# A change to a kernel

A Trainium2 kernel in raw Bass. Each change is traced through the code before it is run; then its result is given, and at the end why.

## The inputs

From the reference program:

~~~python
kernel_name = 'mk_recurrent_d4_jaxref_r8_51d1ce'
~~~

The reference program's inputs, by name, type and shape:

~~~text
L0_attn_x: float32 [16, 256, 128]
L0_attn_mask: bool [256, 256]
L0_attn_Wq: float32 [128, 128]
L0_attn_Wk: float32 [128, 128]
L0_attn_Wv: float32 [128, 128]
L0_attn_Wout: float32 [128, 128]
L0_ffn_Win: float32 [128, 64]
L0_ffn_bin_: float32 [64]
L0_ffn_W1: float32 [64, 16]
L0_ffn_b1: float32 [64, 16]
L0_ffn_W2: float32 [64, 16]
L0_ffn_b2: float32 [64]
L0_ffn_Wout: float32 [64, 128]
L0_ffn_bout: float32 [128]
L1_attn_W_q: float32 [128, 128]
L1_attn_b_q: float32 [128]
L1_attn_W_k: float32 [128, 128]
L1_attn_b_k: float32 [128]
L1_attn_W_v: float32 [128, 128]
L1_attn_b_v: float32 [128]
L1_attn_W_o: float32 [128, 128]
L1_attn_b_o: float32 [128]
L1_ffn_Ws: float32 [8, 128]
L1_ffn_bs: float32 [8]
L1_ffn_W1: float32 [8, 128, 128]
L1_ffn_b1: float32 [8, 128]
L1_ffn_W2: float32 [8, 128, 128]
L1_ffn_b2: float32 [8, 128]
L2_attn_ln_g: float32 [128]
L2_attn_ln_b: float32 [128]
L2_attn_W_in: float32 [128, 512]
L2_attn_conv_w: float32 [256, 1, 4]
L2_attn_conv_b: float32 [256]
L2_attn_W_xp: float32 [256, 40]
L2_attn_W_dt: float32 [8, 256]
L2_attn_dt_bias: float32 [256]
L2_attn_A_log: float32 [256, 16]
L2_attn_D_skip: float32 [256]
L2_attn_W_out: float32 [256, 128]
L2_ffn_Wr: float32 [128, 16]
L2_ffn_br: float32 [16]
L2_ffn_W1: float32 [16, 128, 512]
L2_ffn_b1: float32 [16, 512]
L2_ffn_W2: float32 [16, 512, 128]
L2_ffn_b2: float32 [16, 128]
L3_attn_Wq: float32 [128, 128]
L3_attn_bq: float32 [128]
L3_attn_Wk: float32 [128, 128]
L3_attn_bk: float32 [128]
L3_attn_Wv: float32 [128, 128]
L3_attn_bv: float32 [128]
L3_attn_Wg: float32 [128, 1]
L3_attn_bg: float32 [1]
L3_ffn_wqkv: float32 [2, 128, 1536]
L3_ffn_q_scale: float32 [2, 64]
L3_ffn_k_scale: float32 [2, 64]
L3_ffn_wo: float32 [2, 512, 128]
L3_ffn_ln_g: float32 [2, 128]
L3_ffn_ln_b: float32 [2, 128]
L3_ffn_w1: float32 [2, 128, 682]
L3_ffn_b1: float32 [2, 682]
L3_ffn_w2: float32 [2, 341, 128]
L3_ffn_b2: float32 [2, 128]
~~~

## The kernel

This version passes the check below. Parts that the changes do not touch are left out, as marked.

~~~python
import concourse.bass as bass
from concourse import mybir
from contextlib import ExitStack
from collections import namedtuple
import numpy as np
F32 = mybir.dt.float32
BF16 = mybir.dt.bfloat16
ALU = mybir.AluOpType
ACT = mybir.ActivationFunctionType
AX = mybir.AxisListType
D = 128
SEQ = 256
# ... lines 13 to 15 left out
NH, DH = 16, 8
# ... lines 17 to 19 left out
DI, NS, DTR, TAPS = 256, 16, 8, 4
# ... lines 21 to 27 left out
DEPTH, LH, LD, WIN = 2, 8, 64, 64
# ... lines 29 to 52 left out
W2 = [("g", 1), ("b", 1), ("win", 2 * 2 * 128), ("conv", TAPS * DI), ("cb", 2), ("xp", 2 * 96), ("dt", DI),
# ... lines 54 to 59 left out
    at, _ = columns(parts)
    return record(**{n: tensor[:, a:a + w] for n, (a, w) in at.items()})
class Link:
    def __init__(self, eng, sem):
        self.eng, self.sem, self.n = eng, sem, 0
    def __call__(self, ins):
        self.n += 1
        ins.then_inc(self.sem, 1)
        self.eng.wait_ge(self.sem, self.n)
        return ins
def semaphores(nc, ctx, names):
    return record(**{n: ctx.enter_context(nc.semaphore(n)) for n in names.split()})
def buffers(nc, ctx, tag, **shapes):
    return record(**{n: ctx.enter_context(nc.sbuf_tensor(f"{tag}_{n}", [128, *s[:-1]] if s[-1] is BF16 else [128, *s],
                                                                  BF16 if s[-1] is BF16 else F32))
                              for n, s in shapes.items()})
def clear(nc, s, soft=None):
    if soft is not None:
        for x in soft:
            nc.gpsimd.dma_reset(range(x.num, x.num + 1))
    nums = sorted({x.num for x in s})
    start = nums[0]
    for a, b in zip(nums, nums[1:] + [None]):
        if b != a + 1:
            nc.gpsimd.sem_clear(range(start, a + 1))
            start = b
    nc.all_engine_barrier(sem_only=True)
LN_SEMS = "ln_centred ln_square ln_var ln_rstd xn_ready "
GATE_SEMS = "gate_log gate_arg gate_sigmoid "
LINKS = "act_link dve_link pool_link "
HALVES = [(h, slice(h * T // 2, (h + 1) * T // 2)) for h in range(2)]
WARM = 8
FIRST_MAX = 11
NEXT_MAX = 6
# ... lines 94 to 99 stand in the diff
        nc.tensor.matmul(PB[:, bank, :], c.identb, c.windowb, start=True, stop=True)
def ln_tensor(nc, pe, s, c, src, PB, n=0):
    for h, half in HALVES:
        nc.tensor.matmul(PB[:, h, 0:T // 2], c.centre, src[:, half], start=True, stop=True).then_inc(s.ln_centred, 1)
    for h, half in HALVES:
        pe.wait_ge(s.ln_square, 2 * n + h + 1)
        nc.tensor.matmul(PB[:, 2 + h, 0:T // 2], c.mean, c.lnsq[:, half], start=True, stop=True).then_inc(s.ln_var, 1)
def ln_scalar(nc, act, s, c, PB, link, n=0):
    for h, half in HALVES:
        act.wait_ge(s.ln_centred, 2 * n + h + 1)
        nc.scalar.activation(c.lnsq[:, half], PB[:, h, 0:T // 2], ACT.Square).then_inc(s.ln_square, 1)
    for h, half in HALVES:
        act.wait_ge(s.ln_var, 2 * n + h + 1)
        link(nc.scalar.activation(c.lnr[:, half], PB[:, 2 + h, 0:T // 2], ACT.Ln, bias=c.eps))
        nc.scalar.activation(c.lnr[:, half], c.lnr[:, half], ACT.Exp, scale=-0.5).then_inc(s.ln_rstd, 1)
def ln_vector(nc, dve, s, c, dst, PB, link, n=0):
    for h, half in HALVES:
        dve.wait_ge(s.ln_rstd, 2 * n + h + 1)
        r, u = c.lnr[:, half], c.lnt[:, half]
        link(nc.vector.tensor_tensor(u, r, r, ALU.mult))
        link(nc.vector.scalar_tensor_tensor(out=u, in0=PB[:, 2 + h, 0:T // 2], scalar=c.eps, in1=u, op0=ALU.add, op1=ALU.mult))
        link(nc.vector.scalar_tensor_tensor(out=u, in0=u, scalar=-3.0, in1=r, op0=ALU.add, op1=ALU.mult))
        last = nc.vector.scalar_tensor_tensor(out=dst[:, half], in0=PB[:, h, 0:T // 2], scalar=-0.5, in1=u, op0=ALU.mult, op1=ALU.mult)
    return last
def divide(nc, dst, num, den, recip, tmp, link):
    link(nc.vector.tensor_tensor(tmp, den, recip, ALU.mult))
    link(nc.vector.scalar_tensor_tensor(out=tmp, in0=tmp, scalar=-2.0, in1=recip, op0=ALU.add, op1=ALU.mult))
    return nc.vector.scalar_tensor_tensor(out=dst, in0=num, scalar=-1.0, in1=tmp, op0=ALU.mult, op1=ALU.mult)
def gate_log(nc, s, c, link):
    for h, half in HALVES:
        link(nc.scalar.activation(c.ga[:, half], c.Y[:, half], ACT.Abs))
        link(nc.scalar.activation(c.ga[:, half], c.ga[:, half], ACT.Exp, scale=-1.0))
        nc.scalar.activation(c.ga[:, half], c.ga[:, half], ACT.Ln, bias=c.one).then_inc(s.gate_log, 1)
# ... lines 133 to 136 left out
def gate_scalar(nc, act, s, c, link, n=0):
# ... lines 138 to 141 left out
def gate_vector(nc, dve, s, c, link, n=0):
    gate_times(nc, c, link)
    gate_finish(nc, dve, s, c, link, n)
def gate_finish(nc, dve, s, c, link, n=0):
# ... lines 146 to 175 left out
def att_tensor(nc, pe, s, c, w, b, PB, w_out, masked, beside=None, ahead=None):
# ... lines 177 to 239 left out
    else:
        keep_warm(nc, c, PB, FIRST_MAX)
# ... lines 242 to 271 left out
def copy_query(nc, act, s, b, PB, a, bias):
    act.wait_ge(s.q_ready, a + 1)
    nc.scalar.activation(b.QP[:, a, :], PB[:, 5 * a, :], ACT.Identity, scale=float(DH) ** -0.5,
                         bias=0.0 if bias is None else bias[:, a:a + 1]).then_inc(s.q_copied, 1)
def copy_keys_scalar(nc, act, s, c, b, PB, kadd):
    act.wait_ge(s.k_ready, 2)
    for i in range(2):
        nc.scalar.activation(b.KP[:, 1, i, :], PB[:, 6, :], ACT.Identity, scale=c.kmask[:, i:i + 1],
                             bias=kadd[:, 2 + i:3 + i]).then_inc(s.k1_copied, 1)
# ... lines 281 to 285 left out
def copy_values(nc, dve, s, c, w, PB, masked):
    dve.wait_ge(s.v_ready, 1)
    for i in range(2):
        dst = c.VT[:, :, i::2, DH * i:DH * i + DH]
        src = PB[:, 4, :].rearrange("p (t h i d) -> p i t h d", t=TT, i=2, d=DH)[:, i]
        if masked:
            bias = w.bv.rearrange("p (h i d) -> p i h d", i=2, d=DH)[:, i].unsqueeze(1).broadcast_to([128, TT, NH // 2, DH])
            last = nc.vector.tensor_tensor(dst, src, bias, ALU.add)
# ... lines 294 to 296 left out
def att_scalar(nc, act, s, c, b, PB, link, beside=None, ahead=None):
# ... lines 298 to 308 left out
    def invert(a):
# ... lines 310 to 312 left out
        nc.scalar.activation(b.RG[:, a, :], b.LG[:], ACT.Exp, scale=-1.0).then_inc(s.recip_ready, 1)
# ... lines 314 to 334 left out
def att_vector(nc, dve, s, c, b, PB, link, masked, beside=None, pen=None, ahead=None):
# ... lines 336 to 377 left out
def layer0(nc, c, w, PB):
    with ExitStack() as ctx:
        s = semaphores(nc, ctx, L0_SEMS)
        b = att_buffers(nc, ctx, "l0", H=[8, T])
        with nc.Block() as block:
            @block.tensor
            def _(pe):
# ... lines 385 to 389 left out
                keep_warm(nc, c, PB)
                def ffn(part):
                    if part == 0:
                        nc.tensor.matmul(PB[:, 2, :], w.win, c.XN[:], start=True, stop=True).then_inc(s.in_ready, 1)
                    elif part == 1:
# ... lines 395 to 407 left out
            def _(act):
# ... lines 409 to 411 left out
                def hidden_layer(part):
                    for i in ((0, 2), (4, 6), ())[part]:
                        act.wait_ge(s.hid_vector, 4)
                        nc.scalar.activation(b.H[:, i, :], PB[:, 2, :], ACT.Relu, scale=w.w1c[:, i:i + 1],
                                             bias=w.b1c[:, i:i + 1]).then_inc(s.hid_scalar, 1)
# ... lines 417 to 445 left out
L1_SEMS = (LN_SEMS + LINKS + "q_ready qf_relu qf_ready kv_ready kv_biased kf_ready kvsum_ready "
           "kvsum_masked num_ready den_ready recip_ready ctx_scaled att_ready att_done ones_set "
           "logits_ready logits_shifted route_exp pmax_ready route_ready pmaxT_ready routeT_ready xp_ready "
           "routeT_copied keep_ready hid_ready hid_done ffn_ready y_ready count_ready count_taken yT_ready saved next_loaded ")
def layer1(nc, c, w, r, it, x, x_mid, s_mid, PB):
    with ExitStack() as ctx:
# ... lines 452 to 455 left out
        with nc.Block() as block:
            @block.tensor
            def _(pe):
                ln_tensor(nc, pe, s, c, c.X[:], PB)
                keep_warm(nc, c, PB)
# ... lines 461 to 505 left out
                for e in range(E1 + 1):
# ... lines 507 to 510 left out
                    if e < E1:
                        if e >= 2:
                            pe.wait_ge(s.hid_done, e - 1)
                        nc.tensor.matmul(PB[:, 4 + e % 2, :], w.w1[:, e * 128:(e + 1) * 128], b.XP[:], start=True, stop=False)
                        nc.tensor.matmul(PB[:, 4 + e % 2, :], c.identb[0:E1, e:e + 1].broadcast_to([E1, 128]), b.PEN[0:E1, :],
                                         start=False, stop=True).then_inc(s.hid_ready, 1)
                    if e:
                        pe.wait_ge(s.hid_done, e)
# ... lines 519 to 526 left out
            def _(act):
# ... lines 528 to 533 left out
                nc.scalar.activation(b.QF[:], PB[:, 1, :], ACT.Relu, bias=w.bq).then_inc(s.qf_relu, 1)
# ... lines 535 to 537 left out
                link(nc.scalar.activation(b.LG[:], PB[:, 7, :], ACT.Ln, bias=c.aeps))
                nc.scalar.activation(b.RG[:], b.LG[:], ACT.Exp, scale=-1.0).then_inc(s.recip_ready, 1)
                for e in range(E1):
# ... lines 541 to 543 left out
                    nc.scalar.activation(b.H[:, e % 2, :], PB[:, 4 + e % 2, :], ACT.Relu, bias=w.b1[:, e:e + 1]).then_inc(s.hid_done, 1)
# ... lines 545 to 611 left out
                                        c.decrow.unsqueeze(1).broadcast_to([128, NB, SEQ]), ALU.mult).then_inc(s.qf_ready, 1)
        clear(nc, s)
def place_tokens(nc, c, r, soft, tiles, x_mid, s_mid, y_mid):
    with ExitStack() as ctx:
        s = record(**semaphores(nc, ctx, "dve_link places_ready padded")._asdict(), scattered=soft.soft0)
        off = ctx.enter_context(nc.sbuf_tensor("off", [128, E1], F32))
        pos = ctx.enter_context(nc.sbuf_tensor("pos", [128, tiles], F32))
        idx = ctx.enter_context(nc.sbuf_tensor("idx", [128, tiles], mybir.dt.int32))
        with nc.Block() as block:
            @block.vector
            def _(dve):
                link = Link(dve, s.dve_link)
                link(nc.vector.memset(off[:, 0:1], 0.0))
                for e in range(1, E1):
                    link(nc.vector.tensor_tensor(off[:, e:e + 1], off[:, e - 1:e], r.base[:, e - 1:e], ALU.add))
                link(nc.vector.tensor_tensor(r.route[:], r.route[:], off[:].unsqueeze(1).broadcast_to([128, tiles, E1]), ALU.mult))
                link(nc.vector.tensor_reduce(pos[:], r.route[:], AX.X, ALU.add))
                nc.vector.tensor_tensor(idx[:], pos[:], r.rank[:], ALU.add).then_inc(s.places_ready, 1)
            @block.sync
            def _(sp):
                for n in range(2):
                    beyond = slice((tiles // TT + n) * 128, (tiles // TT + n + 1) * 128)
                    sp.dma_start(x_mid[beyond, :], c.X[:]).then_inc(s.padded, 16)
                    sp.dma_start(s_mid[beyond, :], c.S[:]).then_inc(s.padded, 16)
                sp.wait_ge(s.padded, 64)
            @block.gpsimd
            def _(pool):
                pool.wait_ge(s.places_ready, 1)
                for t in range(tiles):
                    pool.indirect_dma_start(out=y_mid, out_offset=bass.IndirectOffsetOnAxis(ap=idx[:, t:t + 1], axis=0),
                                            in_=r.y[:, t, :], in_offset=None).then_inc(s.scattered, 16)
                pool.wait_ge(s.scattered, 16 * tiles)
# ... lines 644 to 650 stand in the diff
PAIRS = DI // 16
RING = 4
PAIR0, WORK, SMALL, LANE, SUMS = 2, 5, 6, 7, 4
def per_sequence(x):
    return x.rearrange("p (s t) -> p s t", t=SEQ)
def head_buffers(nc, ctx):
    return buffers(nc, ctx, "l2", XN=[3, T], XM=[NB, TAPS - 1 + SEQ], XC=[2, 2, T], ZS=[2, 2, T], DL=[2, 2, T],
                   BC=[T], BT=[2, T], CT=[2, T], EE=[2, T], UU=[2, T])
def mix_semaphores(nc, ctx):
    return record(**{n: ctx.enter_context(nc.semaphore("mix_" + n)) for n in MIX_SEMS.split()})
def load_input(sp, s, b, xn_mid, k):
    sp.dma_start(b.XN[:, k % 3, :], xn_mid[k * 128:(k + 1) * 128, :]).then_inc((s.xn_loaded0, s.xn_loaded1, s.xn_loaded2)[k % 3], 16)
def head_tensor(nc, pe, s, c, w, b, PB, k, step, small=SMALL):
    p = k % 2
    XS, seq = b.XM[:, :, TAPS - 1:], per_sequence
    if step == 0:
        pe.wait_ge((s.xn_loaded0, s.xn_loaded1, s.xn_loaded2)[k % 3], 16 * (k // 3 + 1))
        if k:
            pe.wait_ge(s.c_copied, k)
        nc.tensor.matmul(PB[:, LANE, :], c.centre, b.XN[:, k % 3, :], start=True, stop=True).then_inc(s.ln_centred, 1)
    elif step == 1:
        pe.wait_ge(s.ln_square, k + 1)
        if k >= 2:
            pe.wait_ge(s.out_taken, SLOTS * (k - 1))
        nc.tensor.matmul(PB[:, small, :], c.mean, c.lnsq[:], start=True, stop=True).then_inc(s.ln_var, 1)
    elif step == 3 or step == 4:
        h = step - 3
        if h == 0:
            pe.wait_ge(s.xm_ready, k + 1)
        else:
            pe.wait_ge(s.z_copied, 2 * k + 1)
        nc.tensor.matmul(seq(PB[:, LANE, :]), w.win[:, (2 + h) * 128:(3 + h) * 128], XS, start=True, stop=True).then_inc(s.xz_ready, 1)
    elif step == 5 or step == 6:
        h = step - 5
        if h == 0:
            pe.wait_ge(s.z_copied, 2 * k + 2)
            if k == 0:
                pe.wait_ge(s.taps_ready, 1)
                pe.wait_ge(s.pads_set, 1)
        else:
            pe.wait_ge(s.x_copied, 2 * k + 1)
        for tap in range(TAPS):
            last = nc.tensor.matmul(seq(PB[:, LANE, :]), w.conv[:, tap * DI + h * 128:tap * DI + (h + 1) * 128], b.XM[:, :, tap:tap + SEQ],
                                    start=tap == 0, stop=tap == TAPS - 1)
        last.then_inc(s.conv_ready, 1)
    elif step == 8:
        pe.wait_ge(s.x_copied, 2 * k + 2)
        pe.wait_ge(s.silu_x, k + 1)
        for h in range(2):
            last = nc.tensor.matmul(PB[0:96, LANE, :], w.xp[:, h * 96:(h + 1) * 96], b.XC[:, p, h, :], start=h == 0, stop=h == 1)
        last.then_inc(s.xd_ready, 1)
    elif step == 9 or step == 10:
        h = step - 9
        if h == 0:
            pe.wait_ge(s.bc_copied, k + 1)
        else:
            pe.wait_ge(s.dt_raw, 2 * k + 1)
        nc.tensor.matmul(PB[:, LANE, :], w.dt[64:96, h * 128:(h + 1) * 128], b.BC[64:96, :], start=True, stop=True).then_inc(s.dt_ready, 1)
    elif step == 11:
        pe.wait_ge(s.dt_raw, 2 * k + 2)
        nc.tensor.matmul(PB[:, LANE, :], c.statesel[0:32, :], b.BC[0:32, :],
                         start=True, stop=True).then_inc(s.b_spread, 1)
    elif step == 12:
        pe.wait_ge(s.b_copied, k + 1)
        nc.tensor.matmul(PB[:, LANE, :], c.statesel[32:64, :], b.BC[32:64, :],
                         start=True, stop=True).then_inc(s.c_spread, 1)
def head_scalar(nc, act, s, c, w, b, PB, link, k, step, small=SMALL):
    p = k % 2
    if step == 0:
        act.wait_ge(s.ln_centred, k + 1)
        nc.scalar.activation(c.lnsq[:], PB[:, LANE, :], ACT.Square).then_inc(s.ln_square, 1)
    elif step == 1:
        act.wait_ge(s.ln_var, k + 1)
# ... lines 724 to 729 stand in the diff
            act.wait_ge(s.y_gated, 2 * (k - 1))
        act.wait_ge(s.xz_ready, 2 * k + h + 1)
        nc.scalar.activation(b.ZS[:, p, h, :], PB[:, LANE, :], ACT.Copy).then_inc(s.z_copied, 1)
    elif step == 5 or step == 6:
        h = step - 5
        if k >= 2 and h == 0:
            act.wait_ge(s.y_taken, 2 * (k - 1))
            act.wait_ge(s.drive_ready, k - 1)
        act.wait_ge(s.conv_ready, 2 * k + h + 1)
        nc.scalar.activation(b.XC[:, p, h, :], PB[:, LANE, :], ACT.Identity, bias=w.cb[:, h:h + 1]).then_inc(s.x_copied, 1)
    elif step == 7:
        act.wait_ge(s.z_copied, 2 * k + 2)
        act.wait_ge(s.x_copied, 2 * k + 2)
        link(nc.scalar.activation(b.ZS[:, p], b.ZS[:, p], ACT.Silu))
        nc.scalar.activation(b.XC[:, p], b.XC[:, p], ACT.Silu).then_inc(s.silu_x, 1)
        act.preload_act_table_set(EXP_LN)
    elif step == 8:
        act.wait_ge(s.xd_ready, k + 1)
        nc.scalar.activation(b.BC[0:96, :], PB[0:96, LANE, :], ACT.Copy).then_inc(s.bc_copied, 1)
    elif step == 9 or step == 10:
        h = step - 9
        act.wait_ge(s.dt_ready, 2 * k + h + 1)
        nc.scalar.activation(b.DL[:, p, h, :], PB[:, LANE, :], ACT.Identity, bias=w.dtb[:, h:h + 1]).then_inc(s.dt_raw, 1)
        if h:
            act.wait_ge(s.dt_raw, 2 * k + 2)
            link(nc.scalar.activation(b.EE[:], b.DL[:, p], ACT.Abs))
            link(nc.scalar.activation(b.EE[:], b.EE[:], ACT.Exp, scale=-1.0))
            nc.scalar.activation(b.UU[:], b.EE[:], ACT.Identity, bias=c.one).then_inc(s.dt_u, 1)
    elif step == 11:
        act.wait_ge(s.b_spread, k + 1)
        if k >= 2:
            act.wait_ge(s.part_ready, PAIRS * (k - 1))
        nc.scalar.activation(b.BT[:, p, :], PB[:, LANE, :], ACT.Copy).then_inc(s.b_copied, 1)
    elif step == 12:
        act.preload_act_table_set(LN)
        act.wait_ge(s.dt_error, k + 1)
        nc.scalar.activation(b.UU[:], b.UU[:], ACT.Ln).then_inc(s.dt_log, 1)
        act.preload_act_table_set(EXP_LN)
        act.wait_ge(s.c_spread, k + 1)
        nc.scalar.activation(b.CT[:, p, :], PB[:, LANE, :], ACT.Copy).then_inc(s.c_copied, 1)
def head_vector(nc, dve, s, c, w, b, PB, link, k, step, small=SMALL):
    p = k % 2
    XS, seq = b.XM[:, :, TAPS - 1:], per_sequence
    if step == 2:
        dve.wait_ge(s.ln_rstd, k + 1)
        if k:
            dve.wait_ge(s.conv_ready, 2 * k)
# ... lines 777 to 784 stand in the diff
    elif step == 13:
        dve.wait_ge(s.dt_log, k + 1)
        link(nc.vector.tensor_tensor(b.EE[:], b.UU[:], b.EE[:], ALU.subtract))
        nc.vector.scalar_tensor_tensor(out=b.DL[:, p], in0=b.DL[:, p], scalar=0.0, in1=b.EE[:], op0=ALU.max,
                                       op1=ALU.add).then_inc(s.delta_ready, 1)
ROUTE_SEMS = (LN_SEMS + GATE_SEMS + LINKS + "loaded0 loaded1 saved0 saved1 y_turned y_taken x_gated logits_ready logits_shifted route_exp "
              "route_ready count_ready count_taken idx_ready rows_turned rows_copied "
              "zero_set tails_ready padded ")
def layer2_route(nc, c, w, r, soft, mix, head, x_mid, s_mid, y_mid, xn_mid, xs_mid, PB):
    with ExitStack() as ctx:
        s = record(**semaphores(nc, ctx, ROUTE_SEMS)._asdict(), scattered0=soft.soft0, scattered1=soft.soft1)
        b = buffers(nc, ctx, "l2r", YI=[2, TT, 128], SI=[2, T], X=[2, T], XN=[2, T], XR=[2, TT, 128], LO=[TT, E2], EX=[TT, E2],
                    OA=[TT, E2], OB=[TT, E2], OC=[TT, E2], WK=[TT, E2], WA=[2, TT, E2], M1=[TT], SM=[TT], FP=[2 * TT * CHUNKS],
                    CT=[E2], NF=[E2, TOKENS // 128], NT=[E2], EN=[E2], GE=[TILES, E2], GS=[TILES, E2], TE=[TILES], TS=[TILES], ZR=[128], SH=[E2], SD=[E2],
                    PG=[2 * TT * CHUNKS, E2], PS=[2 * TT * CHUNKS])
        places = ctx.enter_context(nc.sbuf_tensor("places", [128, 2 * TT * CHUNKS], mybir.dt.int32))
        tails = ctx.enter_context(nc.sbuf_tensor("tails", [128, E2], mybir.dt.int32))
        loaded, saved, scattered = (s.loaded0, s.loaded1), (s.saved0, s.saved1), (s.scattered0, s.scattered1)
        spread = lambda x, k: x.unsqueeze(2).broadcast_to([128, TT, k])
        def of(i):
            return c._replace(X=b.X[:, i % 2, :], S=b.SI[:, i % 2, :], XN=b.XN[:, i % 2, :])
        def zero_tails(eng, banks):
            eng.wait_ge(s.zero_set, 1)
            eng.wait_ge(s.tails_ready, 1)
            for e in banks:
                row = eng.value_load(tails[0:1, e:e + 1], min_val=0, max_val=E2 * REGION - 128)
                eng.dma_start(xs_mid[bass.ds(row, 128), :], b.ZR[:]).then_inc(s.padded, 16)
        with nc.Block() as block:
            @block.sync
            def _(sp):
                def load(i):
                    sp.dma_start(b.YI[:, i % 2], y_mid[i * T:(i + 1) * T, :].rearrange("(t p) d -> p t d", p=128)).then_inc(loaded[i % 2], 16)
# ... lines 817 to 838 left out
            def _(pe):
# ... lines 840 to 879 left out
                for step in range(1, PAIRS):
                    head_tensor(nc, pe, mix, c, w, head, PB, 0, step, WORK)
                    keep_warm(nc, c, PB, HEAD_WARM[step], 1)
            @block.scalar
            def _(act):
# ... lines 885 to 903 left out
                for step in range(1, PAIRS):
                    head_scalar(nc, act, mix, c, w, head, PB, link, 0, step, WORK)
            @block.vector
            def _(dve):
# ... lines 908 to 954 left out
                nc.vector.tensor_tensor(taps, taps, w.win[:, 0:DI].unsqueeze(1).broadcast_to([128, TAPS, DI]), ALU.mult).then_inc(mix.taps_ready, 1)
# ... lines 956 to 976 left out
                head_vector(nc, dve, mix, c, w, head, PB, link, 0, 2, WORK)
# ... lines 978 to 1004 left out
                for step in (11, 13):
                    head_vector(nc, dve, mix, c, w, head, PB, link, 0, step, WORK)
            @block.gpsimd
            def _(pool):
                nc.gpsimd.memset(b.ZR[:], 0.0).then_inc(s.zero_set, 1)
                nc.gpsimd.memset(head.XM[:, :, 0:TAPS - 1], 0.0).then_inc(mix.pads_set, 1)
# ... lines 1011 to 1021 left out
def layer2_mix(nc, c, w, wf, r, s, soft, head, x_mid, xn_mid, s_mid, xs_mid, ys_mid, PB):
    with ExitStack() as ctx:
# ... lines 1024 to 1029 left out
        rows_loaded, first_loaded, second_loaded = (s.rows_loaded0, s.rows_loaded1), (s.first_loaded0, s.first_loaded1), (s.second_loaded0, s.second_loaded1)
# ... lines 1031 to 1035 left out
        with nc.Block() as block:
            @block.sync
            def _(sp):
                def load_tile(j):
# ... lines 1040 to 1045 left out
                    if j >= 2:
                        sp.wait_ge(s.hid_done, 4 * (j - 1))
                    sp.dma_start(b.WB[:, j % 2, 0:V2], matrices[:, 0:V2]).then_inc(first_loaded[j % 2], 16)
# ... lines 1049 to 1057 left out
                for j in range(TILES):
# ... lines 1059 to 1061 left out
                    k = j // SLOTS
                    if k and j % SLOTS == 2:
# ... lines 1064 to 1069 left out
                load_gated(nc, sp, c, 0, x_mid, s_mid, s.first_loaded)
                store_sum(CHUNKS - 1)
                sp.wait_ge(s.first_loaded, 32)
# ... lines 1073 to 1076 left out
            def _(pe):
# ... lines 1078 to 1082 left out
                def spread_pairs(k, n):
# ... lines 1084 to 1086 left out
                    if ahead:
                        pe.wait_ge(s.decay_ready, g + 1)
# ... lines 1089 to 1092 left out
                    if g:
                        pe.wait_ge(s.drive_done, g)
                    for e in range(2):
                        if ahead:
                            spread(0, b.DL, k1, n1, e).then_inc(s.delta_spread, 1)
                        spread(PAIR0, b.DU, k, n, e).then_inc(s.drive_spread, 1)
                def add_states(k, q):
                    h, i, _ = place(2 * q)
                    pe.wait_ge(s.part_ready, PAIRS * k + 2 * q + 2)
# ... lines 1102 to 1108 left out
                    last.then_inc(s.y_added, 1)
                def project(k):
                    pe.wait_ge(s.y_gated, 2 * k + 2)
                    pe.wait_ge(s.hid_done, 4 * SLOTS * (k + 1))
                    for h in range(2):
                        last = nc.tensor.matmul(PB[:, WORK, :], w.out[:, h * 128:(h + 1) * 128], b.YG[:, h, :], start=h == 0, stop=h == 1)
                    last.then_inc(s.mamba_ready, 1)
                def tile_rows(j):
                    k = j // SLOTS
                    pe.wait_ge(rows_loaded[j % 2], 16 * (j // 2 + 1))
                    if j >= 2:
                        pe.wait_ge(s.out_taken, j - 1)
                    if j % SLOTS == 0 and k + 1 < CHUNKS:
                        pe.wait_ge(s.xm_ready, k + 2)
                    nc.tensor.transpose(PB[:, SMALL, 0:128], b.XR[:, j % 2, :], c.ident).then_inc(s.rows_ready, 1)
                def tile_hidden(j):
                    k = j // SLOTS
                    pe.wait_ge(s.rows_taken, j + 1)
                    pe.wait_ge(first_loaded[j % 2], 16 * (j // 2 + 1))
                    if j:
                        pe.wait_ge(s.hid_done, 4 * j)
                    if j % SLOTS == 0 and k:
                        pe.wait_ge(s.s_added, k)
                    for i in range(4):
                        last = nc.tensor.matmul(PB[:, WORK, i * 128:(i + 1) * 128], b.WB[:, j % 2, i * 128:(i + 1) * 128], b.XT[:], start=True, stop=True)
                    last.then_inc(s.hid_ready, 1)
                def tile_out(j):
                    pe.wait_ge(s.hid_done, 4 * j + 4)
                    pe.wait_ge(second_loaded[j % 2], 16 * (j // 2 + 1))
                    if j % SLOTS < SLOTS - 1:
                        pe.wait_ge(s.rows_taken, j + 2)
                    if j:
                        pe.wait_ge(s.out_taken, j)
                    for i in range(4):
                        nc.tensor.matmul(PB[:, SMALL, 0:128], b.H[:, i, :], b.WB[:, j % 2, V2 + i * 128:V2 + (i + 1) * 128], start=i == 0, stop=False)
                    nc.tensor.matmul(PB[:, SMALL, 0:128], c.ones[0:1, :], b.WB[0:1, j % 2, B2:B2 + 128], start=False, stop=True).then_inc(s.out_ready, 1)
                pe.wait_ge(s.delta_ready, 1)
                for e in range(2):
                    spread(0, b.DL, 0, 0, e).then_inc(s.delta_spread, 1)
                for k in range(CHUNKS):
                    for n in range(PAIRS):
                        spread_pairs(k, n)
                        j = SLOTS * k + n - FIRST
                        if FIRST + 2 <= n < FIRST + 2 + SLOTS:
                            tile_out(j - 2)
                        if FIRST + 1 <= n < FIRST + 1 + SLOTS:
                            tile_hidden(j - 1)
                        if n == 1 and k:
                            add_states(k - 1, PAIRS // 2 - 1)
                        if n >= 3 and n % 2:
# ... lines 1159 to 1168 stand in the diff
            def _(act):
                link = Link(act, s.act_link)
                def decay(g):
                    h, i, strip = place(g % PAIRS)
                    if g >= 2:
                        act.wait_ge(s.state_ready, g - 1)
                    for e in range(2):
                        act.wait_ge(s.delta_spread, 2 * g + e + 1)
                        group = 16 * h + 4 * (strip + e) + i
                        last = nc.scalar.activation(b.DA[:, g % 2, e, :].rearrange("p (s t) -> p s t", t=SEQ)[:, :, 1:SEQ],
                                                    PB[:, e, :].rearrange("p (s t) -> p s t", t=SEQ)[:, :, 1:SEQ],
                                                    ACT.Exp, scale=c.aneg[:, group:group + 1])
                    last.then_inc(s.decay_ready, 1)
                def tile_rows(j):
                    act.wait_ge(s.rows_ready, j + 1)
                    if j:
                        act.wait_ge(s.hid_ready, j)
                    nc.scalar.activation(b.XT[:], PB[:, SMALL, 0:128], ACT.Copy).then_inc(s.rows_taken, 1)
                def tile_hidden(j):
                    act.wait_ge(s.hid_ready, j + 1)
                    for i in range(4):
                        nc.scalar.activation(b.H[:, i, :], PB[:, WORK, i * 128:(i + 1) * 128], ACT.Relu,
                                             bias=b.WB[:, j % 2, B1 + i:B1 + i + 1]).then_inc(s.hid_done, 1)
                def tile_out(j):
                    act.wait_ge(s.out_ready, j + 1)
                    if j >= 2:
                        act.wait_ge(tile_stored[j % 2], 16 * (j // 2))
                    nc.scalar.activation(b.YO[:, j % 2, :], PB[:, SMALL, 0:128], ACT.Copy).then_inc(s.out_taken, 1)
                decay(0)
                for k in range(CHUNKS):
                    for n in range(PAIRS):
                        j = SLOTS * k + n - FIRST
                        if FIRST + 2 <= n < FIRST + 2 + SLOTS:
# ... lines 1202 to 1204 left out
                        if FIRST + 1 <= n < FIRST + 1 + SLOTS:
                            tile_hidden(j - 1)
                        if FIRST <= n < FIRST + SLOTS:
# ... lines 1208 to 1211 left out
            def _(dve):
                link = Link(dve, s.dve_link)
                def drive(k, n):
                    g = PAIRS * k + n
                    if n == 0:
                        dve.wait_ge(s.b_copied, k + 1)
                    if g >= 2:
                        dve.wait_ge(s.state_ready, g - 1)
                    dve.wait_ge(s.drive_spread, 2 * g + 2)
                    nc.vector.tensor_tensor(b.DB[:, g % 2], PB[:, PAIR0:PAIR0 + 2, :], b.BT[:, k % 2, :].unsqueeze(1).broadcast_to([128, 2, T]),
                                            ALU.mult).then_inc(s.drive_done, 1)
                    dve.wait_ge(s.drive_done, g + 1)
                    dve.wait_ge(s.decay_ready, g + 1)
                    if g >= RING:
                        dve.wait_ge(s.y_added, (g - RING) // 2 + 1)
                    nc.vector.tensor_tensor_scan(b.ST[:, g % RING].rearrange("p k t -> p (k t)"), b.DA[:, g % 2].rearrange("p k t -> p (k t)"),
                                                 b.DB[:, g % 2].rearrange("p k t -> p (k t)"), 0.0, ALU.mult, ALU.add).then_inc(s.state_ready, 1)
                def take_sums(k, h):
                    dve.wait_ge(s.y_added, PAIRS // 2 * k + PAIRS // 4 * (h + 1))
                    if k and h == 0:
                        dve.wait_ge(s.mamba_ready, k)
                    nc.vector.scalar_tensor_tensor(out=b.YG[:, h, :], in0=b.XC[:, k % 2, h, :], scalar=w.dskip[:, h:h + 1], in1=PB[:, SUMS, :],
                                                   op0=ALU.mult, op1=ALU.add).then_inc(s.y_taken, 1)
                def add_input(k):
                    dve.wait_ge(s.mamba_ready, k + 1)
                    if k:
                        dve.wait_ge(s.s_stored, 16 * k)
                    nc.vector.tensor_tensor(SO[:], PB[:, WORK, :], b.XN[:, k % 3, :], ALU.add).then_inc(s.s_added, 1)
                dve.wait_ge(s.gaps_set, 1)
                for k in range(CHUNKS):
                    for n in range(PAIRS):
                        if k and n == 2:
                            take_sums(k - 1, 1)
# ... lines 1245 to 1251 stand in the diff
                take_sums(CHUNKS - 1, 1)
                add_input(CHUNKS - 1)
            @block.gpsimd
            def _(pool):
                def drives(k):
                    pool.wait_ge(s.delta_ready, k + 1)
                    pool.wait_ge(s.silu_x, k + 1)
                    if k >= 2:
                        pool.wait_ge(s.drive_done, PAIRS * (k - 1))
                    nc.gpsimd.tensor_tensor(b.DU[:, k % 2], b.DL[:, k % 2], b.XC[:, k % 2], ALU.mult).then_inc(s.drive_ready, 1)
                def gated(k, h):
                    pool.wait_ge(s.y_taken, 2 * k + h + 1)
                    pool.wait_ge(s.silu_x, k + 1)
                    nc.gpsimd.tensor_tensor(b.YG[:, h, :], b.YG[:, h, :], b.ZS[:, k % 2, h, :], ALU.mult).then_inc(s.y_gated, 1)
                nc.gpsimd.memset(b.DA[:].rearrange("p a k (s t) -> p (a k s) t", t=SEQ)[:, :, 0:1], 0.0).then_inc(s.gaps_set, 1)
                nc.gpsimd.tensor_copy(r.places[:], r.idx[:, :, 0:TT]).then_inc(s.places_copied, 1)
                drives(0)
                for k in range(CHUNKS):
                    for n in range(PAIRS):
                        g = PAIRS * k + n
                        if n == 0:
                            pool.wait_ge(s.c_copied, k + 1)
                        if k and n == 2:
                            gated(k - 1, 1)
                        if n == 10:
                            gated(k, 0)
                        pool.wait_ge(s.state_ready, g + 1)
                        nc.gpsimd.tensor_tensor(b.ST[:, g % RING], b.ST[:, g % RING], b.CT[:, k % 2, :].unsqueeze(1).broadcast_to([128, 2, T]),
                                                ALU.mult).then_inc(s.part_ready, 1)
                        if n == 13 and k + 1 < CHUNKS:
                            drives(k + 1)
                rows = [(a, t) for a in range(2) for t in range(TT)]
                pool.wait_ge(s.places_copied, 1)
# ... lines 1285 to 1312 left out
def ahead_rstd(nc, act, s, c, PB):
    act.wait_ge(s.ln_var, 1)
    nc.scalar.activation(c.lnr[:], PB[:, 3, :], ACT.Ln, bias=c.eps).then_inc(s.ln_logged, 1)
    act.wait_ge(s.ln_logged, 1)
    nc.scalar.activation(c.lnr[:], c.lnr[:], ACT.Exp, scale=-0.5).then_inc(s.ln_rstd, 1)
# ... lines 1318 to 1321 left out
    link(nc.vector.scalar_tensor_tensor(out=u, in0=PB[:, 3, :], scalar=c.eps, in1=u, op0=ALU.add, op1=ALU.mult))
    link(nc.vector.scalar_tensor_tensor(out=u, in0=u, scalar=-3.0, in1=r, op0=ALU.add, op1=ALU.mult))
# ... lines 1324 to 1334 left out
def gate_powers(nc, c, h, link):
    nc.scalar.activation(h.GI[:], h.GU[:, T:T + TT], ACT.Exp)
    link(nc.scalar.activation(h.GA[:, 0:T], h.GU[:, 0:T], ACT.Exp))
    return nc.scalar.activation(h.PJ[:], h.GA[:, 0:T], ACT.Exp, scale=-float(np.log(SEQ - 2)), bias=c.pow)
# ... lines 1339 to 1349 left out
def penalty(nc, c, h, k, link):
    sq, step = divmod(k, 5)
    both, gates = slice(2 * sq, 2 * sq + 2), slice(sq * SEQ, (sq + 1) * SEQ)
# ... lines 1353 to 1356 left out
    elif step == 1:
        link(nc.vector.tensor_tensor(t2, t2, two(h.GA), ALU.min))
    elif step == 2:
        link(nc.vector.scalar_tensor_tensor(out=t1, in0=t1, scalar=0.0, in1=t2, op0=ALU.max, op1=ALU.add))
    elif step == 3:
        link(nc.vector.scalar_tensor_tensor(out=pen, in0=pen, scalar=1.0, in1=t1, op0=ALU.min, op1=ALU.mult))
# ... lines 1363 to 1369 left out
def output_log(nc, c, o, link):
    link(nc.scalar.activation(o.G, o.Y, ACT.Abs))
    link(nc.scalar.activation(o.G, o.G, ACT.Exp, scale=-1.0))
    return nc.scalar.activation(o.G, o.G, ACT.Ln, bias=c.one)
# ... lines 1374 to 1416 left out
def layer3_prepare(nc, c, w, r, soft, h, x_mid, s_mid, ys_mid, PB):
    with ExitStack() as ctx:
        s = record(**semaphores(nc, ctx, AHEAD_SEMS + LINKS + "next_loaded places_copied ga_taken ga_logged gu_ready gi_ready ")._asdict(),
                   gathered=soft.soft0)
        with nc.Block() as block:
# ... lines 1422 to 1427 left out
            def _(pe):
                keep_warm(nc, c, PB, READY_WARM[0], 0)
                pe.wait_ge(s.y_gated, 1)
                turn_tokens(nc, c, PB, 7).then_inc(s.yT_ready, 1)
                keep_warm(nc, c, PB, READY_WARM[1], 0)
                pe.wait_ge(s.x_ready, 1)
                nc.tensor.matmul(PB[:, 2, :], c.centre, h.X[:], start=True, stop=True).then_inc(s.ln_centred, 1)
                keep_warm(nc, c, PB, READY_WARM[2], 0)
                pe.wait_ge(s.ln_square, 1)
                nc.tensor.matmul(PB[:, 3, :], c.mean, c.lnsq[:], start=True, stop=True).then_inc(s.ln_var, 1)
                keep_warm(nc, c, PB, READY_WARM[3], 0)
                pe.wait_ge(s.xn_ready, 1)
                ahead_gates(nc, h, w, PB).then_inc(s.gate_ready, 1)
                keep_warm(nc, c, PB, READY_WARM[4], 0)
            @block.scalar
            def _(act):
# ... lines 1444 to 1449 left out
                link(nc.scalar.activation(c.ga[:], c.ga[:], ACT.Exp, scale=-1.0))
                nc.scalar.activation(c.ga[:], c.ga[:], ACT.Ln, bias=c.one).then_inc(s.gate_log, 1)
# ... lines 1452 to 1458 left out
                link(nc.scalar.activation(h.GU[:], h.GU[:], ACT.Exp, scale=-1.0))
                act.preload_act_table_set(LN)
                nc.scalar.activation(h.GU[:], h.GU[:], ACT.Ln, bias=c.one).then_inc(s.ga_logged, 1)
# ... lines 1462 to 1490 left out
            def _(pool):
                nc.gpsimd.tensor_copy(r.places[:], r.idx[:, :, TT:2 * TT]).then_inc(s.places_copied, 1)
                pool.wait_ge(s.places_copied, 1)
# ... lines 1494 to 1497 left out
def layer3_attention(nc, c, w, r, it, h, PB, out=None):
    with ExitStack() as ctx:
# ... lines 1500 to 1502 left out
        with nc.Block() as block:
            @block.tensor
            def _(pe):
                att_project(nc, pe, s, c._replace(XN=h.XN), w, PB)
                def ahead(part):
                    if part == 0:
# ... lines 1509 to 1511 left out
                        keep_warm(nc, c, PB, NEXT_MAX, 4)
                        pe.wait_ge(s.y_copied, 1)
                    elif part == 1:
# ... lines 1515 to 1519 left out
                    elif part == 2:
# ... lines 1521 to 1530 left out
            def _(act):
# ... lines 1532 to 1542 left out
                def ahead(n):
# ... lines 1544 to 1546 left out
                    elif n == 1:
                        act.wait_ge(s.ga_abs, 1)
                        nc.scalar.activation(c.ga[:], c.ga[:], ACT.Exp, scale=-1.0).then_inc(s.ga_exp, 1)
                    elif n == 2:
                        act.wait_ge(s.ga_exp, 1)
                        nc.scalar.activation(c.ga[:], c.ga[:], ACT.Ln, bias=c.one).then_inc(s.gate_log, 1)
                    elif n == 4:
                        act.wait_ge(s.gate_arg, 1)
                        nc.scalar.activation(c.gb[:], c.gb[:], ACT.Exp).then_inc(s.gate_sigmoid, 1)
                    elif n == BATCHES - 1:
# ... lines 1557 to 1561 left out
                    elif n == BATCHES:
# ... lines 1563 to 1565 left out
            def _(dve):
# ... lines 1567 to 1578 left out
                def ahead(n):
# ... lines 1580 to 1583 left out
                    elif n == BATCHES:
                        dve.wait_ge(s.kept, 2)
                        ahead_norm(nc, dve, s, c, h, PB, link)
                    elif n == BATCHES + 1:
# ... lines 1588 to 1623 left out
L3F_SEMS = (LN_SEMS + GATE_SEMS + LINKS + "pad_set shift_done raw_ready squared multiplied norm_ready norm_taken rnorm_ready "
            "first_turned second_turned both_ready v_ready v_copied win_ready win_max win_exped win_recip prob_ready probT_ready "
            "probT_copied ctx_ready ctx_copied o_ready x_added hn_ready gate_in_ready gelu_done val_ready hid_ready "
            "out_ready layer_done x_done xT_ready x_copied x_stored places_copied next_loaded ga_logged gu_ready gi_ready ")
NW = SEQ // WIN
SCORES = 4
# ... lines 1630 to 1632 left out
def layer3_ffn(nc, c, ws, r, soft, it, h, x_mid, s_mid, ys_mid, PB, more=True):
    with ExitStack() as ctx:
# ... lines 1635 to 1642 left out
        with nc.Block() as block:
            @block.tensor
            def _(pe):
                for l in range(DEPTH):
# ... lines 1647 to 1673 left out
                    def scores(m):
# ... lines 1675 to 1685 left out
                        for e in range(2):
                            nc.tensor.matmul(PB[:, SCORE_BANKS[(m + e) % SCORES], :], c.identb, c.windowb, start=False, stop=True,
# ... lines 1688 to 1739 left out
                    keep_warm(nc, c, PB)
                    pe.wait_ge(s.ln_rstd, 2 * l + 2)
                    keep_warm(nc, c, PB, LATE)
# ... lines 1743 to 1751 left out
            def _(act):
                link = Link(act, s.act_link)
                act.preload_act_table_set(EXP_LN)
                for l in range(DEPTH):
                    w, u0, a0 = ws[l], l * U, l * A
                    def inverse(v):
                        act.wait_ge(s.norm_ready, l * P + v + 1)
                        nc.scalar.activation(b.NR[:, v % 2, :], PB[:, 4 + v % 2, :], ACT.Relu, bias=c.normlow).then_inc(s.norm_taken, 1)
                        act.wait_ge(s.norm_taken, l * P + v + 1)
                        link(nc.scalar.activation(b.NR[:, v % 2, :], b.NR[:, v % 2, :], ACT.Ln, scale=NORM_SCALE, bias=c.normhigh))
                        if v >= 2:
                            act.wait_ge(s.both_ready, l * P + v - 1)
                        nc.scalar.activation(b.RN[:, v % 2, :], b.NR[:, v % 2, :], ACT.Exp, scale=-0.5, bias=c.lnnorm).then_inc(s.rnorm_ready, 1)
                    if more and l == 0:
                        link(nc.scalar.activation(h.GU[:], h.GA[:], ACT.Abs))
                        link(nc.scalar.activation(h.GU[:], h.GU[:], ACT.Exp, scale=-1.0))
# ... lines 1768 to 1784 left out
                    for m in range(A + 4):
# ... lines 1786 to 1791 left out
                        if m < A:
# ... lines 1793 to 1796 left out
                            for win in range(NW):
                                w0 = slice(win * 128, (win + 1) * 128)
                                last = nc.scalar.activation(b.PP[:, m % SCORES, w0], PB[:, SCORE_BANKS[m % SCORES], w0], ACT.Exp,
                                                            scale=8.0, bias=b.MN[:, m % SCORES, win:win + 1], accum_out=b.SM[:, m % SCORES, win:win + 1])
# ... lines 1801 to 1804 left out
                    for i, (f0, fn) in enumerate(FT):
                        act.wait_ge(s.gate_in_ready, 3 * l + i + 1)
                        nc.scalar.activation(b.G[0:fn, i, :], PB[0:fn, 2 + i, :], ACT.Gelu, bias=w.bgl[0:fn, i:i + 1]).then_inc(s.gelu_done, 1)
                    if more and l == 0:
                        act.preload_act_table_set(LN)
                        nc.scalar.activation(h.GU[:], h.GU[:], ACT.Ln, bias=c.one).then_inc(s.ga_logged, 1)
                    act.preload_act_table_set(EXP_LN)
            @block.vector
            def _(dve):
# ... lines 1814 to 1820 left out
                seq = lambda x: x.rearrange("p (s t) -> p s t", t=SEQ)
                for l in range(DEPTH):
# ... lines 1823 to 1835 left out
                    for i in range(P):
                        if i < P:
                            cos, sin = (c.kcos, c.ksin) if i % 2 else (c.qcos, c.qsin)
                            for half in range(2):
                                scale = (w.ks if i % 2 else w.qs)[:, half:half + 1]
# ... lines 1841 to 1843 left out
                                for j, table in enumerate((cos, sin)):
                                    last = nc.vector.scalar_tensor_tensor(out=seq(b.CS[:, i % 2, 2 * half + j, :]), in0=seq(PB[:, 2 * (i % 2) + half, :]),
                                                                          scalar=scale, in1=two(table), op0=ALU.mult, op1=ALU.mult)
# ... lines 1847 to 1877 left out
                    now, before = (lambda x: seq(x[0:64, :])), (lambda x: seq(x[64:128, :])[:, :, 0:SEQ - 1])
# ... lines 1879 to 1914 left out
            def _(pool):
                nc.gpsimd.memset(b.HS[64:128, :, 0:1], 0.0).then_inc(s.pad_set, 1)
                pool.wait_ge(s.pad_set, 1)
                if more:
                    nc.gpsimd.tensor_copy(r.places[:], r.idx[:, :, bass.ts(it + 2, TT)]).then_inc(s.places_copied, 1)
                for l in range(DEPTH):
                    u0 = l * U
                    for i in range(P):
                        if i < P:
# ... lines 1924 to 1926 left out
                            if more:
                                if l == 0 and i == 0:
                                    pool.wait_ge(s.places_copied, 1)
# ... lines 1930 to 1938 left out
def network(nc, x, consts, w0, w1, w2, w2f, w3, w3f, out):
    tokens = out.shape[0]
    chunks = tokens // T
    with ExitStack() as ctx:
        def sb(name, parts):
            return ctx.enter_context(nc.sbuf_tensor(name, [128, columns(parts)[1]], F32))
# ... lines 1945 to 1953 left out
        identb = ctx.enter_context(nc.sbuf_tensor("identb", [128, 128], BF16))
        windowb = ctx.enter_context(nc.sbuf_tensor("windowb", [128, 512], BF16))
        c = record(**c._asdict(), **keep._asdict(), identb=identb[:], windowb=windowb[:])
        PB = ctx.enter_context(nc.psum_tensor("PB", [128, 8, 512], F32))
# ... lines 1958 to 1963 left out
        def whole(name, *shape):
            return ctx.enter_context(nc.sbuf_tensor(name, [128, *shape], mybir.dt.int32))
        r2 = record(idx=whole("idx2", 2, tokens // 128 + 2 * TT), places=whole("places2", 2, TT), bank=whole("bank2", TILES),
                    row=whole("row2", TILES), **buffers(nc, ctx, "r2", gate=[2, tokens // 128 + 2 * TT], base=[TT + 1, E2])._asdict())
        with ExitStack() as first:
# ... lines 1969 to 1971 left out
            with ExitStack() as pro:
                s = semaphores(nc, pro, "x_loaded loaded exped folded shifts_ready fold_ready dve_link pool_link")
                with nc.Block() as block:
# ... lines 1975 to 1997 left out
                    def _(dve):
# ... lines 1999 to 2017 left out
                        nc.vector.tensor_copy(c.identb, c.ident)
                        nc.vector.tensor_copy(c.windowb, c.window)
# ... lines 2020 to 2053 left out
def constants():
# ... lines 2055 to 2085 left out
    scale = base[None, :] ** ((t - SEQ // 2) / f(WIN // 2))[:, None]
    rep = lambda a: np.tile(a.T, (4, 1))
    cos, sin = np.cos(fr), np.sin(fr)
    k["qcos"], k["qsin"], k["kcos"], k["ksin"] = rep(cos * scale), rep(sin * scale), rep(cos / scale), rep(sin / scale)
# ... lines 2090 to 2123 left out
def layouts(i):
# ... lines 2125 to 2140 left out
    w2 = dict(g=i["L2_attn_ln_g"][:, None], b=i["L2_attn_ln_b"][:, None], win=i["L2_attn_W_in"],
              conv=rep(i["L2_attn_conv_w"].reshape(DI, TAPS).T.reshape(-1)), cb=cols(i["L2_attn_conv_b"]), xp=halves(spread_states(i["L2_attn_W_xp"])), dt=np.concatenate([np.zeros((64, DI), np.float32), i["L2_attn_W_dt"]]),
# ... lines 2143 to 2184 left out
~~~

## The check

Each version is built for the chip and then run in the instruction-level simulator with its race detector on. The run must end, and the outputs must be finite and agree with the reference within bounds. A version can fail by a data race, a semaphore race, a deadlock, NaN or inf, wrong values, a read of memory that it has not written, or a refusal by the build. The simulator fills memory that was never written with NaN and refuses most reads of bytes that still belong to an earlier tile.

## Change 1, to the kernel above

~~~diff
--- before.py
+++ after.py
@@ -94,6 +94,7 @@
 NEXT_TOKENS = 6
 LATE = 10
 HEAD_WARM = (0, 12, 0, 1, 1, 1, 10, 0, 1, 1, 0, 3, 12, 0, 0, 0)
+STEP_WARM = {1: 8, 2: 8, 4: 5, 8: 5, 14: 4, 15: 6}
 READY_WARM = (10, 16, 2, 10, 56)
 def keep_warm(nc, c, PB, count=WARM, bank=7):
     for _ in range(count):
@@ -644,7 +645,7 @@
         clear(nc, s, soft)
 MIX_SEMS = (LN_SEMS + LINKS + "xn_loaded0 xn_loaded1 xn_loaded2 s_stored rows_loaded0 rows_loaded1 first_loaded0 first_loaded1 second_loaded0 second_loaded1 tile_stored0 tile_stored1 rows_ready rows_taken hid_ready hid_done out_ready out_taken "
             "taps_ready xm_ready xz_ready z_copied conv_ready x_copied silu_x xd_ready bc_copied dt_ready dt_raw dt_u dt_error dt_log delta_ready drive_ready "
-            "b_spread b_copied c_spread c_copied pads_set gaps_set places_copied first_loaded delta_spread drive_spread decay_ready drive_done state_ready part_ready y_added "
+            "b_spread b_copied c_spread c_copied pads_set gaps_set places_copied first_loaded xm_scaled delta_spread drive_spread decay_ready drive_done state_ready part_ready y_added "
             "y_taken y_gated mamba_ready s_added ")
 SLOTS = TILES // CHUNKS
 FIRST = 4
@@ -724,6 +725,10 @@
         link(nc.scalar.activation(c.lnr[:], PB[:, small, :], ACT.Ln, bias=c.eps))
         link(nc.scalar.activation(c.lnr[:], c.lnr[:], ACT.Exp, scale=-0.5))
         nc.scalar.activation(c.lnt[:], c.lnr[:], ACT.Square).then_inc(s.ln_rstd, 1)
+    elif step == 2:
+        act.wait_ge(s.xm_scaled, k + 1)
+        XS = b.XM[:, :, TAPS - 1:]
+        nc.scalar.activation(XS, XS, ACT.Identity, scale=w.g, bias=w.b).then_inc(s.xm_ready, 1)
     elif step == 3 or step == 4:
         h = step - 3
         if k >= 2 and h == 0:
@@ -777,8 +782,7 @@
         v, u = c.lnr[:], c.lnt[:]
         link(nc.vector.scalar_tensor_tensor(out=u, in0=PB[:, small, :], scalar=c.eps, in1=u, op0=ALU.add, op1=ALU.mult))
         link(nc.vector.scalar_tensor_tensor(out=u, in0=u, scalar=-3.0, in1=v, op0=ALU.add, op1=ALU.mult))
-        link(nc.vector.scalar_tensor_tensor(out=XS, in0=seq(PB[:, LANE, :]), scalar=-0.5, in1=seq(u), op0=ALU.mult, op1=ALU.mult))
-        nc.vector.tensor_scalar(XS, XS, w.g, w.b, ALU.mult, ALU.add).then_inc(s.xm_ready, 1)
+        nc.vector.scalar_tensor_tensor(out=XS, in0=seq(PB[:, LANE, :]), scalar=-0.5, in1=seq(u), op0=ALU.mult, op1=ALU.mult).then_inc(s.xm_scaled, 1)
     elif step == 11:
         dve.wait_ge(s.dt_u, k + 1)
         nc.vector.scalar_tensor_tensor(out=b.EE[:], in0=b.UU[:], scalar=-1.0, in1=b.EE[:], op0=ALU.add, op1=ALU.subtract).then_inc(s.dt_error, 1)
@@ -1159,10 +1163,23 @@
                             add_states(k, (n - 3) // 2)
                         if FIRST <= n < FIRST + SLOTS:
                             tile_rows(j)
-                        if n == 2 and k:
+                        if n == 3 and k:
                             project(k - 1)
                         if k + 1 < CHUNKS:
+                            if n == 8:
+                                pe.wait_ge(s.x_copied, 2 * k + 4)
+                                keep_warm(nc, c, PB, STEP_WARM[8], LANE)
                             head_tensor(nc, pe, s, c, w, b, PB, k + 1, n)
+                            if n == 1 and k:
+                                pe.wait_ge(s.hid_done, 4 * SLOTS * k)
+                            if n == 1 or n == 2:
+                                keep_warm(nc, c, PB, STEP_WARM[n], WORK)
+                            if n == 4:
+                                pe.wait_ge(s.z_copied, 2 * k + 4)
+                                keep_warm(nc, c, PB, STEP_WARM[n], LANE)
+                            if n == 14 or n == 15:
+                                pe.wait_ge(s.c_copied, k + 2)
+                                keep_warm(nc, c, PB, STEP_WARM[n], LANE)
                 add_states(CHUNKS - 1, PAIRS // 2 - 1)
                 project(CHUNKS - 1)
             @block.scalar
@@ -1245,7 +1262,7 @@
                         if n == 10:
                             take_sums(k, 0)
                         drive(k, n)
-                        if k and n == 3:
+                        if k and n == 4:
                             add_input(k - 1)
                         if k + 1 < CHUNKS:
                             head_vector(nc, dve, s, c, w, b, PB, link, k + 1, n)
~~~

### Trace

**Step 1, the diff in order.**
- `STEP_WARM`: a new table of filler-matmul counts, with keys 1, 2, 4, 8, 14, 15.
- `MIX_SEMS`: gains `xm_scaled`.
- `head_scalar`: gains step 2, an in-place `Identity` on `b.XM[:, :, 3:]` with `scale=w.g, bias=w.b`, incrementing `xm_ready`.
- `head_vector` step 2: loses its last `tensor_scalar`. The centring product now increments `xm_scaled` and no longer goes through `link`.
- Tensor loop: `project(k - 1)` moves from n=2 to n=3. Fillers go into WORK (bank 5) at n=1, 2 and into LANE (bank 7) at n=4, 8, 14, 15, with waits on `hid_done`, `z_copied`, `x_copied`, `c_copied`.
- Vector loop: `add_input(k - 1)` moves from n=3 to n=4.

**Step 2, names and operands.** Every `STEP_WARM` index used has a key. `keep_warm` writes `PB[:, bank, :]` from `c.identb` and `c.windowb`. Both are copied in the prologue into tensors held by the outermost context, and the route phase already calls `keep_warm` with this `c`. `w.g` and `w.b` are one-column slices, so they are [128,1] pointer operands. The Trainium skill gives the activation as func(scale·in+bias), with scale and bias each an immediate or a [128,1] pointer, so the arithmetic equals the removed multiply and add. The input and output patterns are identical, so the in-place write has no shifted overlap.

**Step 3, does the Scalar engine see `w.g` loaded?** The Vector engine read `w.g` and `w.b` at this point before, so its own order after the load was sufficient. The Scalar read follows `act.wait_ge(s.xm_scaled, k + 1)`, incremented by a Vector instruction, and inherits that order.

**Step 4, the `XM` chain, k=0 in the route.** Scalar runs `for step in range(1, PAIRS)`, so step 2 is visited. Vector calls `head_vector(..., 0, 2, WORK)`, which waits `ln_rstd` 1 from Scalar step 1, then links two writes of `u`, writes `XS` and sets `xm_scaled` to 1. Scalar waits 1, rescales and sets `xm_ready` to 1. Tensor step 3 waits `xm_ready` 1 before reading `XS`.

Can Scalar stall in a cycle here? Its next work, step 3, needed `xz_ready`, hence `xm_ready`, hence the same Vector instruction, in the earlier version too. The stall only moves earlier in the same chain. The Pool memset touches columns 0:3 only; the conv waits `pads_set`.

**Step 5, the same chain in the mix loop.** Is step 2 of `head_scalar` called there? Lines 1208 to 1211 are left out; steps 3 to 12 for k+1 can come only from such a call with n, and `xm_ready` depends on it.

Take k=1, n=2, g=18, chunk 2. Scalar waits `xm_scaled` 3. Vector reaches it after `take_sums(0, 1)`, which needs `y_added` 8 from Tensor at n=1, and after `drive(1, 2)`, which needs `drive_spread` 38, `decay_ready` 19, `state_ready` 17 and `y_added` (18−4)//2+1 = 8. With `decay(0)` before the loop, the printed count puts `decay(18)` at n=1, before Scalar step 2. No Vector wait here needs a later Scalar instruction.

Vector's rewrite of `XS` for chunk 2 waits `conv_ready` 4, which follows all of chunk 1's `XS` reads and Scalar's earlier rescale.

**Step 6, the PSUM banks formerly freed by Vector's `xm_ready`.** Vector reads SMALL and LANE in step 2. Tensor's `tile_rows` at n=4 waits `xm_ready` k+2 before writing SMALL, and step 3 waits it before writing LANE. Now `xm_ready` comes from Scalar after `xm_scaled`, and `xm_scaled` is attached to the last Vector instruction; the SMALL read before it was linked. Both reads are complete first. `lnt` is reused by Scalar in the next chunk, after Scalar itself waited `xm_scaled`. This closes.

**Step 7, WORK fillers at n=1 and n=2.** Who can still read bank 5? At k=0 the mix has not used it; the route's Vector read precedes `xm_ready` 1, already awaited by Tensor.

For k=1, Scalar's `tile_hidden` of chunk 0 read it, and `pe.wait_ge(s.hid_done, 4 * SLOTS * k)` covers all those tiles. These run by n = FIRST+SLOTS, which must fit below 16 for tile work to be complete, so the wait is reachable.

For k=2, `add_input(0)` read WORK in chunk 1 at n=4. Did Tensor await it? `tile_hidden` with `j % SLOTS == 0 and k` waited `s_added` 1 in chunk 1. At k=CHUNKS−1 the fillers are skipped. The WORK reader `add_input(k - 1)` waits `mamba_ready` k, which follows the fillers and `project` on the in-order Tensor queue.

**Step 8, moving `project` and `add_input`.** At k=1, n=3 Tensor runs `add_states(1, 0)`, then `project(0)`, waiting `y_gated` 2 (Pool n=2, after Vector's `take_sums(0, 1)` at n=2) and `hid_done` 4·SLOTS. Neither needs Tensor past n=3.

Vector at n=4 runs `drive(1, 4)`, needing `y_added` 16//2+1 = 9 from `add_states(1, 0)` and the n=4 spread, then `add_input(0)` on `mamba_ready` 1. Tensor's `tile_hidden` at n=5 waits `s_added` 1. That is one slot after the increment in program position, and Vector needs nothing from Tensor beyond n=4, so there is no cycle.

`YG` half 0 is rewritten at n=10 under `mamba_ready`. `add_input` reads XN slot (k−1)%3 one slot later; the load into that slot sits in omitted lines near `j % SLOTS == 2`, so its wait is not visible.

**Step 9, LANE fillers.** At n=4, step 4's matmul is read by Scalar, which raises `z_copied` to 2(k+1)+2 = 2k+4, the awaited value. Can Scalar get there? Its n=4 `tile_rows` needs `rows_ready` from Tensor earlier at n=4 and `hid_ready` j from before. Step 3's `y_gated` 2k is Pool work at n=2. Yes.

At n=8 the wait is `x_copied` 2k+4, the total after step 6; step 7 writes nothing to LANE. Step 8 then writes partitions 0:96 with `start=True`, so filler data is not accumulated.

At n=14 and 15 the wait is `c_copied` k+2, raised by Scalar step 12, LANE's last reader. That needs `dt_error` k+2 from Vector at n=11, before Tensor's n=14. Chunk k+2's step 0 overwrites with `start=True`. Every wait matches its count.

**Step 10, weighing.** No fault was followed to a failure. The riskiest new access is the filler into WORK at n=1; the `hid_done` wait before it and the earlier `s_added` wait in `tile_hidden` close it. The residue is the unseen XN load wait and the unseen Scalar loop order. The forecast is that the version passes.

Verdict before the run: it passes the check (chance of passing: 90 in 100).

### Result

The version passed the check. It also gave the right result on a Trainium2 chip.

## Why change 1 passed

A near version failed with a data race:

~~~text
PsumBankConflict: PSUM bank conflict (core 0): Activation READ(PB) and the earlier PE WRITE(PB) both use PSUM bank 6, partitions 0-31, and nothing orders them: the earlier instruction is PE instruction #2972 and engine Activation is only synchronized with PE instructions through #2966.
Prior Instruction I-6387 :  PE Matmult out=[dt.float32@PB_set+3200:[[4096, 128], [1, 384]]] in=[dt.bfloat16@windowb_set:[[512, 128], [1, 384]], dt.bfloat16@identb_set:[[128, 128], [1, 128]]] start_tensor_calc=True stop_tensor_calc=True tile_size=(128, 128) tile_position=(0, 0) 
[cut]
~~~

From that version to this one:

~~~diff
--- before.py
+++ after.py
@@ -95,5 +95,5 @@
 LATE = 10
 HEAD_WARM = (0, 12, 0, 1, 1, 1, 10, 0, 1, 1, 0, 3, 12, 0, 0, 0)
-STEP_WARM = {1: 8, 2: 8, 3: 3, 4: 5, 8: 5, 15: 5}
+STEP_WARM = {1: 8, 2: 8, 4: 5, 8: 5, 14: 4, 15: 6}
 READY_WARM = (10, 16, 2, 10, 56)
 def keep_warm(nc, c, PB, count=WARM, bank=7):
@@ -1150,10 +1150,4 @@
                 for e in range(2):
                     spread(0, b.DL, 0, 0, e).then_inc(s.delta_spread, 1)
-                def fill(n):
-                    for _ in range(STEP_WARM.get(n, 0)):
-                        if n in (1, 2):
-                            nc.tensor.matmul(PB[:, WORK, :], c.identb, c.windowb, start=True, stop=True)
-                        else:
-                            nc.tensor.matmul(PB[:, SMALL, 128:512], c.identb, c.windowb[:, 0:384], start=True, stop=True)
                 for k in range(CHUNKS):
                     for n in range(PAIRS):
@@ -1174,10 +1168,17 @@
                         if k + 1 < CHUNKS:
                             if n == 8:
-                                fill(n)
+                                pe.wait_ge(s.x_copied, 2 * k + 4)
+                                keep_warm(nc, c, PB, STEP_WARM[8], LANE)
                             head_tensor(nc, pe, s, c, w, b, PB, k + 1, n)
-                            if n != 8:
-                                if n == 1 and k:
-                                    pe.wait_ge(s.hid_done, 4 * SLOTS * k)
-                                fill(n)
+                            if n == 1 and k:
+                                pe.wait_ge(s.hid_done, 4 * SLOTS * k)
+                            if n == 1 or n == 2:
+                                keep_warm(nc, c, PB, STEP_WARM[n], WORK)
+                            if n == 4:
+                                pe.wait_ge(s.z_copied, 2 * k + 4)
+                                keep_warm(nc, c, PB, STEP_WARM[n], LANE)
+                            if n == 14 or n == 15:
+                                pe.wait_ge(s.c_copied, k + 2)
+                                keep_warm(nc, c, PB, STEP_WARM[n], LANE)
                 add_states(CHUNKS - 1, PAIRS // 2 - 1)
                 project(CHUNKS - 1)
~~~

The change adds writes to shared PSUM banks, so the easiest break is a filler matmul landing in a bank that another engine is still reading.

The near version shows this. Its `fill` wrote `PB[:, SMALL, 128:512]` for the keys of its `STEP_WARM` outside 1 and 2, which are 3, 4, 8 and 15. The message's destination `PB_set+3200` is 6·512+128, so it is that 384-column write into bank 6. Scalar reads bank 6 at columns 0:128 in `tile_rows` and `tile_out`. The columns are disjoint, yet the message names the bank and partitions 0-31 and says nothing orders the pair. The Trainium skill's PSUM page gives the same rule: engines collide by bank and quadrant, not by address. Which read it was is not printed; a `tile_rows` or `tile_out` read is likely.

This version drops the fillers at 3, adds a group at 14, and puts all of them outside 1 and 2 in LANE, each group after a wait for the bank's last Scalar reader: `pe.wait_ge(s.z_copied, 2 * k + 4)` at 4, `pe.wait_ge(s.x_copied, 2 * k + 4)` at 8, `pe.wait_ge(s.c_copied, k + 2)` at 14 and 15. Each equals the total that Scalar reaches for chunk k+1. Later Scalar reads of LANE wait for a newer matmul on the same Tensor queue. The WORK fillers at 1 and 2 stand behind `pe.wait_ge(s.hid_done, 4 * SLOTS * k)`, which the near version also had.

The trace in hindsight. The forecast was right. Step 9 decided it: it matched each LANE filler to the wait on that bank's last reader, the place where the near version's SMALL fillers had no such wait. Step 7 did the same for WORK. Step 10 named WORK at n=1 as riskiest, while the near run broke on SMALL.



Step 5 rested on left-out Scalar lines for the step 2 call and for the place of `decay(18)`. Step 7 took it that the tile work fits below 16, with the value of SLOTS unprinted. Step 8 left the XN load wait open. The pass reports no race or deadlock from any of these in the simulated run, and the chip run gave the right result.

To carry over. When filler matmuls are added to a PSUM bank that another engine reads, look for a wait on the last reader of that whole bank before the fillers; disjoint columns of the same bank do not separate them.
